# A change to a kernel

A Trainium2 kernel in Tile. Each change is traced through the code before it is run; then its result is given, and at the end why.

## The inputs

From the reference program:

~~~python
kernel_name = 'mk_flamingo_gated_d4_seqx_r8_a0c88b'
~~~

The reference program's inputs, by name, type and shape:

~~~text
x: float32 [8, 256, 128]
ctx_1024: float32 [8, 256, 128]
g_xattn: float32 [4]
g_ffn: float32 [4]
L0_xattn_random_features: float32 [8, 32]
L0_ffn_W_qkv: float32 [128, 384]
L0_ffn_b_qkv: float32 [384]
L0_ffn_W_gate: float32 [128, 8]
L0_ffn_b_gate: float32 [8]
L0_ffn_W_experts: float32 [8, 128, 128]
L0_ffn_b_experts: float32 [8, 128]
L1_xattn_Wq: float32 [128, 512]
L1_xattn_Wkv: float32 [128, 1024]
L1_xattn_Wout: float32 [512, 128]
L1_xattn_bout: float32 [128]
L1_ffn_w_router: float32 [128, 8]
L1_ffn_fc1_w: float32 [8, 128, 256]
L1_ffn_fc2_w: float32 [8, 128, 128]
L1_ffn_gate_w: float32 [128, 256]
L1_ffn_up_w: float32 [128, 256]
L1_ffn_down_w: float32 [256, 128]
L2_xattn_Wq: float32 [128, 128]
L2_xattn_bq: float32 [128]
L2_xattn_Wk: float32 [128, 128]
L2_xattn_bk: float32 [128]
L2_xattn_Wv: float32 [128, 128]
L2_xattn_bv: float32 [128]
L2_xattn_Wo: float32 [128, 128]
L2_xattn_bo: float32 [128]
L2_ffn_shared_w1: float32 [128, 512]
L2_ffn_shared_b1: float32 [512]
L2_ffn_shared_w2: float32 [512, 128]
L2_ffn_shared_b2: float32 [128]
L2_ffn_router_w: float32 [128, 8]
L2_ffn_router_b: float32 [8]
L2_ffn_exp_w1: float32 [8, 128, 512]
L2_ffn_exp_b1: float32 [8, 512]
L2_ffn_exp_w2: float32 [8, 512, 128]
L2_ffn_exp_b2: float32 [8, 128]
L3_xattn_Wq: float32 [128, 128]
L3_xattn_bq: float32 [128]
L3_xattn_Wk: float32 [128, 128]
L3_xattn_bk: float32 [128]
L3_xattn_Wv: float32 [128, 128]
L3_xattn_bv: float32 [128]
L3_xattn_Wo: float32 [128, 128]
L3_xattn_bo: float32 [128]
L3_ffn_sim_matrix: float32 [128, 16]
L3_ffn_gates: float32 [16]
L3_ffn_q_proj: float32 [16, 128, 128]
L3_ffn_k_proj: float32 [16, 128, 128]
L3_ffn_v_proj: float32 [16, 128, 128]
L3_ffn_o_proj: float32 [16, 128, 128]
~~~

## The kernel

This version passes the check below. Parts that the changes do not touch are left out, as marked.

~~~python
import math
from contextlib import ExitStack
import concourse.bass as bass
import concourse.tile as tile
from concourse import bass_isa, mybir
from concourse.masks import make_identity
from concourse._compat import with_exitstack
F32 = mybir.dt.float32
U32 = mybir.dt.uint32
AF = mybir.ActivationFunctionType
ALU = mybir.AluOpType
AX = mybir.AxisListType
P = 128
D = 128
B = 8
S = 256
NG = 4
NT = 4
W = NT * P
LN_EPS = 1e-5
LOWEST = -3.4028234663852886e38
PSUM = bass.MemoryType.PSUM
@with_exitstack
def gated_blocks_kernel(ctx: ExitStack, tc: tile.TileContext, a, out, sublayers=8):
    nc = tc.nc
    ctx.enter_context(nc.allow_non_contiguous_dma(reason="small biases"))
    const = ctx.enter_context(tc.tile_pool(name="const", bufs=1))
    wts = ctx.enter_context(tc.tile_pool(name="wts", bufs=1))
    act = ctx.enter_context(tc.tile_pool(name="act", bufs=2))
    small = ctx.enter_context(tc.tile_pool(name="small", bufs=4))
    psum = ctx.enter_context(tc.tile_pool(name="psum", bufs=2, space=PSUM))
    def cst(shape, name, dt=F32):
        return const.tile(shape, dt, tag=name, name=name)
    def wt(shape, name, tag=None):
        return wts.tile(shape, F32, tag=tag or name, name=name)
    def ps(tag):
        if tag in ("s", "t"):
            return pair()[:, 0:512]
        return psum.tile([P, 512], F32, tag=f"ps_{tag}", name=f"ps_{tag}")
    def pair():
        return psum.tile([P, 1024], F32, tag="ps_s", name="ps_s")
    def load(dst, src):
        nc.sync.dma_start(out=dst, in_=src)
    xs = []
    for g in range(NG):
        xg = cst([P, NT, D], f"x{g}")
        load(xg, a["x"].flatten_outer_dims()[g * W : (g + 1) * W, :].rearrange("(t p) d -> p t d", p=P))
        xs.append(xg)
    def big():
        return wts.tile([P, 8192], F32, tag="big", name="big")
    big0 = big()
    ctx_tok = big0[:, 0:2048].rearrange("p (n d) -> p n d", d=D)
    ctx_sq = big0[:, 2048:4096]
    for g in range(NG):
        load(
            ctx_tok[:, g * NT : (g + 1) * NT, :],
            a["ctx_1024"].flatten_outer_dims()[g * W : (g + 1) * W, :].rearrange("(t p) d -> p t d", p=P),
        )
    ident = cst([P, P], "ident")
    make_identity(nc, ident)
    ones_row = cst([1, P], "ones_row")
    nc.gpsimd.memset(ones_row, 1.0)
    ones_sq = cst([P, P], "ones_sq")
    nc.gpsimd.memset(ones_sq, 1.0)
    neg_half = cst([P, 16], "neg_half")
    nc.gpsimd.memset(neg_half, -0.5)
    keep = cst([P, P], "keep")
    nc.gpsimd.affine_select(
        out=keep, in_=ones_sq, pattern=[[1, P]], compare_op=ALU.is_ge, fill=0.0, base=0, channel_multiplier=-1
    )
    hmask = cst([P, 16], "hmask")
    nc.gpsimd.affine_select(
        out=hmask, in_=ones_sq[:, 0:16], pattern=[[-8, 16]], compare_op=ALU.is_ge, fill=0.0, base=0, channel_multiplier=1
    )
    nc.gpsimd.affine_select(
        out=hmask, in_=hmask, pattern=[[8, 16]], compare_op=ALU.is_ge, fill=0.0, base=7, channel_multiplier=-1
    )
    bmask = cst([P, 4, 9], "bmask")
    nc.gpsimd.affine_select(
        out=bmask.rearrange("p j d -> p (j d)"), in_=ones_sq[:, 0:36], pattern=[[-32, 4], [0, 9]],
        compare_op=ALU.is_ge, fill=0.0, base=0, channel_multiplier=1,
    )
    nc.gpsimd.affine_select(
        out=bmask.rearrange("p j d -> p (j d)"), in_=bmask.rearrange("p j d -> p (j d)"), pattern=[[32, 4], [0, 9]],
        compare_op=ALU.is_ge, fill=0.0, base=31, channel_multiplier=-1,
    )
    aug = cst([P, 1], "aug")
    aug4 = cst([P, 4], "aug4")
    nc.gpsimd.affine_select(
        out=aug4, in_=ones_sq[:, 0:4], pattern=[[-32, 4]], compare_op=ALU.is_equal, fill=0.0, base=-8, channel_multiplier=1
    )
    nc.vector.tensor_reduce(aug, aug4, AX.X, ALU.add)
    nmzs = [cst([P, 2, 4, 4, 32], f"nmz{i}") for i in range(2)]
    for nmz in nmzs:
        nc.gpsimd.memset(nmz, 0.0)
    iota_i = cst([P, 16], "iota_i", mybir.dt.int32)
    nc.gpsimd.iota(iota_i, pattern=[[1, 16]], base=0, channel_multiplier=0)
    iota = cst([P, 16], "iota")
    nc.gpsimd.tensor_copy(iota, iota_i)
    tgx = cst([P, 4], "tgx")
    tgf = cst([P, 4], "tgf")
    for t, n in ((tgx, "g_xattn"), (tgf, "g_ffn")):
        raw = small.tile([P, 4], F32, tag="graw", name="graw", bufs=2)
        load(raw, a[n].partition_broadcast(P))
        nc.scalar.activation(t, raw, AF.Tanh)
    def staged(src, rows, cols):
        t = act.tile([P, 384], F32, tag="stage", name="stage")
        load(t[0:rows, 0:cols], src)
        return t[0:rows, 0:cols]
    def padded(name, tag):
        t = wt([P, 16, 32], name, tag)
        nc.gpsimd.memset(t, 0.0)
        return t
    def padded_bias(src, name):
        t = wt([P, 4], name)
        nc.gpsimd.memset(t, 0.0)
        for r in range(4):
            load(t[32 * r : 32 * r + 8, :], src.rearrange("(c r d) -> r d c", r=4, d=8)[r])
        return t
    def bcast(src, name, n):
        t = wt([P, n], name)
        load(t, src.partition_broadcast(P))
        return t
    def row(src, name):
        t = wt([1, src.shape[0]], name)
        load(t, src.unsqueeze(0))
        return t
    dm_scale = 128.0 ** (-0.25)
# ... lines 129 to 133 left out
    nc.gpsimd.tensor_tensor(
        bd, hmask.unsqueeze(2).to_broadcast([P, 16, 32]), rf.unsqueeze(1).to_broadcast([P, 16, 32]), ALU.mult
    )
    hmask_n = wt([P, 16], "hmask_n")
    nc.vector.tensor_scalar_mul(hmask_n, hmask, -0.5 * dm_scale * dm_scale)
    bdh = wt([P, 16, 32], "bdh")
    nc.vector.tensor_copy(bdh, hmask_n.unsqueeze(2).to_broadcast([P, 16, 32]))
    bdf = bd.rearrange("p h m -> p (h m)")
    bdhf = bdh.rearrange("p h m -> p (h m)")
    def head_weights(wq, bq, wk, bk, wv, bv, n, tags):
        r = {}
        for w, b, k in ((wq, bq, "q"), (wk, bk, "k")):
            r["w" + k] = padded(f"w{k}{n}", tags[k])
            nc.gpsimd.tensor_copy(r["w" + k][:, :, 0:8], w.rearrange("p (h d) -> p h d", d=8))
            r["b" + k] = padded_bias(b, f"b{k}{n}")
        r["wv"] = wt([P, D], f"wv{n}")
        nc.gpsimd.tensor_copy(r["wv"], wv)
        r["bv"] = bcast(bv, f"bv{n}", D)
        return r
    def transposed(src):
        st = staged(src, P, D)
        pt = ps("m")
        nc.tensor.transpose(pt[:, 0:P], st, ident)
        t = act.tile([P, 384], F32, tag="stage", name="stage_t")
        nc.vector.tensor_copy(t[:, 0:P], pt[:, 0:P])
        return t[:, 0:P]
# ... lines 160 to 172 left out
    def layer_norm(g):
        xg = xs[g]
        st = small.tile([P, NT, 6], F32, tag="st", name="st", bufs=2)
        mv = small.tile([P, NT, 2], F32, tag="mv", name="mv", bufs=2)
# ... lines 177 to 179 left out
        ve = small.tile([P, NT], F32, tag="ve", name="ve")
        nc.vector.tensor_scalar_add(ve, mv[:, :, 1], LN_EPS)
        rstd = small.tile([P, NT], F32, tag="rstd", name="rstd")
        nc.gpsimd.tensor_tensor(rstd, ve, neg_half[:, 0:NT], ALU.pow)
        xn = act.tile([P, NT, D], F32, tag="xn", name="xn")
        pt = ps("m")
        for t in range(NT):
            nc.vector.tensor_scalar(
                xn[:, t, :], xg[:, t, :], mv[:, t, 0:1], rstd[:, t : t + 1], ALU.subtract, ALU.mult
            )
            nc.tensor.transpose(pt[:, t * P : (t + 1) * P], xn[:, t, :], ident)
        xnT = act.tile([P, W], F32, tag="xnT", name="xnT")
        nc.scalar.copy(xnT, pt)
        return xn, xnT
    def add_gated(g, t, src, gate):
        nc.vector.scalar_tensor_tensor(xs[g][:, t, :], src, gate, xs[g][:, t, :], ALU.mult, ALU.add)
    def heads_T(w, src, bias, scale, tag):
        dst = act.tile([P, 4, W], F32, tag=tag, name=tag)
        wf = w.rearrange("p h d -> p (h d)") if len(w.shape) == 3 else w
        for c in range(4):
            pp = ps("m")
            nc.tensor.matmul(pp, lhsT=wf[:, c * P : (c + 1) * P], rhs=src, start=True, stop=True)
            if bias is not None:
                nc.vector.tensor_scalar(dst[:, c, :], pp, bias[:, c : c + 1], scale, ALU.add, ALU.mult)
            elif scale != 1.0:
                nc.scalar.mul(dst[:, c, :], pp, scale)
            else:
                nc.scalar.copy(dst[:, c, :], pp)
        return dst
    def values16(w, srcT, bias, width=9):
        va = act.tile([P, 2, 16, width], F32, tag="va", name="va")
        if width > 9:
            nc.gpsimd.memset(va[:, :, :, 8:width], 0.0)
        nc.gpsimd.memset(va[:, :, :, 8:9], 1.0)
        pp = ps("m")
        for t in range(2):
# ... lines 216 to 218 left out
        for t in range(2):
            nc.vector.tensor_tensor(
                va[:, t, :, 0:8],
                pp[:, t * P : (t + 1) * P].rearrange("p (h d) -> p h d", d=8),
                bias.rearrange("p (h d) -> p h d", d=8),
                ALU.add,
            )
        return va
    def softmax_pair(sp, rounds):
        e = act.tile([P, 2, S], F32, tag="e", name="e", bufs=3)
        if not rounds:
            nm = small.tile([P, 2], F32, tag="nm", name="nm")
            nc.vector.tensor_reduce(nm, sp, AX.X, ALU.max, negate=True)
            for j in range(2):
                nc.scalar.activation(e[:, j, :], sp[:, j, :], AF.Exp, bias=nm[:, j : j + 1])
            return e
        s = act.tile([P, 2, S], F32, tag="s", name="s", bufs=2)
        nc.scalar.copy(s, sp)
        wk = act.tile([P, 2, S], F32, tag="wk", name="wk", bufs=2)
        nm = small.tile([P, 2], F32, tag="nm", name="nm")
        for j in range(2):
            for i in range(rounds):
                src = s if i == 0 else wk
                m8 = small.tile([P, 8], F32, tag="m8", name="m8")
                nc.vector.max(m8, src[:, j, :])
                if i == 0:
                    nc.gpsimd.tensor_scalar_mul(nm[:, j : j + 1], m8[:, 0:1], -1.0)
                    nc.scalar.activation(e[:, j, :], s[:, j, :], AF.Exp, bias=nm[:, j : j + 1])
                nc.vector.match_replace(wk[:, j, :], m8, src[:, j, :], LOWEST)
            nc.vector.scalar_tensor_tensor(
                e[:, j, :], wk[:, j, :], LOWEST, e[:, j, :], ALU.is_equal, ALU.mult
            )
        return e
    def transposed_pair(e, on_act):
        pt = ps("t").rearrange("p (j n q) -> p j n q", j=2, n=2)
        for j in range(2):
            for n in range(2):
                nc.tensor.transpose(pt[:, j, n, :], e[:, j, n * P : (n + 1) * P], ident)
        eT = act.tile([P, 2, 2, P], F32, tag="eT", name="eT", bufs=2)
        if on_act:
            nc.scalar.copy(eT, pt)
        else:
            nc.vector.tensor_copy(eT, pt)
        return eT
    def in_stages(items, *stages):
        held = {}
        n = len(items)
        for i in range(n + len(stages) - 1):
            for k, stage in enumerate(stages):
                if 0 <= i - k < n:
                    held[i - k] = stage(items[i - k], held.get(i - k))
            held.pop(i - len(stages) + 1, None)
    def attention(prepare, done, rows, dh, rounds):
        R = P // rows
        n_o = 4 * R if 4 * R * (dh + 1) <= 512 else 2 * R
        ready = {}
        live = {}
        def scores(it, _):
            g, bb, qc, cp, r = it
            if g not in ready:
# ... lines 279 to 291 left out
            return softmax_pair(sp, rounds)
        def turn(it, e):
            return transposed_pair(e, on_act=bool(rounds))
        def weigh(it, eT):
# ... lines 296 to 299 left out
            if r == 0 and cp == 0:
                live["o_sb"] = act.tile([P, 4 * R, dh], F32, tag="o_sb", name="o_sb")
# ... lines 302 to 313 left out
            if r == R - 1 and (cp == 1 or n_o < 4 * R):
                h0 = 0 if n_o == 4 * R else cp * n_o
                ov = o[:, 0 : n_o * (dh + 1)].rearrange("p (h d) -> p h d", d=dh + 1)
                rec = small.tile([P, 16], F32, tag="rec", name="rec")
# ... lines 318 to 331 left out
    def attention_T(prepare, done):
        n_b = 0
        for g in range(NG):
            qT, kT, vas = prepare(g)
            for bb in range(2):
                k0 = bb * S
                nmz = nmzs[n_b % 2]
                n_b += 1
                for qc in range(2):
                    q0 = k0 + qc * P
                    for cp in range(2):
                        for rp in range(2):
                            sp = pair().rearrange("p (r c k) -> p r c k", r=2, c=2)
                            for j in range(2):
                                for i in range(2):
                                    rs = slice(32 * (2 * rp + i), 32 * (2 * rp + i) + 32)
                                    nc.tensor.matmul(
                                        sp[:, i, j, :],
                                        lhsT=qT[rs, 2 * cp + j, q0 : q0 + P],
                                        rhs=kT[rs, 2 * cp + j, k0 : k0 + S],
                                        start=True,
                                        stop=True,
                                    )
                            nc.vector.tensor_reduce(
                                nmz[:, qc, 2 * cp : 2 * cp + 2, 2 * rp : 2 * rp + 2, 8].rearrange("p c r -> p r c"),
                                sp, AX.X, ALU.max, negate=True,
                            )
                pt = pair().rearrange("p (c q) -> p c q", c=4)
                for c in range(4):
                    for qc in range(2):
                        nc.tensor.transpose(
                            pt[:, c, qc * P : (qc + 1) * P], nmz[:, qc, c].rearrange("p r d -> p (r d)"), ident
                        )
                nc.vector.tensor_tensor(qT[:, :, k0 : k0 + S], qT[:, :, k0 : k0 + S], pt, ALU.add)
                oTs = []
                for cp in range(2):
                    o = ps("o").rearrange("p (c q) -> p c q", c=2)
                    for j in range(2):
                        c = 2 * cp + j
                        es = []
                        for rp in range(2):
                            sp = pair().rearrange("p (r n q) -> p r n q", r=2, n=2)
                            for n in range(2):
                                for i in range(2):
                                    rs = slice(32 * (2 * rp + i), 32 * (2 * rp + i) + 32)
                                    nc.tensor.matmul(
                                        sp[:, i, n, :],
                                        lhsT=kT[rs, c, k0 + n * P : k0 + (n + 1) * P],
                                        rhs=qT[rs, c, k0 : k0 + S],
                                        start=True,
                                        stop=True,
                                    )
                            e = act.tile([P, 2, 2, S], F32, tag="e", name="eT2", bufs=3)
                            nc.scalar.activation(e, sp, AF.Exp)
                            es.append(e)
                        for n in range(2):
                            for r in range(4):
                                nc.tensor.matmul(
                                    o[32 * r : 32 * r + 32, j, :],
                                    lhsT=vas[bb][:, n, 4 * c + r, :],
                                    rhs=es[r // 2][:, r % 2, n, :],
                                    start=(n == 0),
                                    stop=(n == 1),
                                )
                    oT = act.tile([P, 2, S], F32, tag="oT2", name="oT2", bufs=2)
                    nc.scalar.copy(oT, o)
                    oTs.append(oT)
                for qc in range(2):
                    pn = ps("m").rearrange("p (c r d) -> p c r d", c=4, r=4)
                    for c in range(4):
                        nc.tensor.transpose(
                            pn[:, c].rearrange("p r d -> p (r d)"), oTs[c // 2][:, c % 2, qc * P : (qc + 1) * P], ident
                        )
                    rec = small.tile([P, 4, 4], F32, tag="rec", name="rec")
                    nc.vector.reciprocal(rec, pn[:, :, :, 8])
                    o_sb = act.tile([P, 4, 4, 8], F32, tag="o_sb", name="o_sb")
                    nc.vector.tensor_tensor(
                        o_sb, pn[:, :, :, 0:8], rec.unsqueeze(3).to_broadcast([P, 4, 4, 8]), ALU.mult
                    )
                    done(g, 2 * bb + qc, o_sb.rearrange("p c r d -> p (c r d)"))
    def top2(lg, E):
        m8 = small.tile([P, NT, 8], F32, tag="r_m8", name="r_m8", bufs=2)
        ix = small.tile([P, NT, 8], U32, tag="r_ix", name="r_ix", bufs=2)
# ... lines 415 to 417 left out
        fx = small.tile([P, NT, 2], F32, tag="r_fx", name="r_fx", bufs=2)
        nc.vector.tensor_copy(fx, ix[:, :, 0:2])
        io = iota[:, 0:E].unsqueeze(1).to_broadcast([P, NT, E])
        one = small.tile([P, NT, E], F32, tag="r_one", name="r_one", bufs=2)
        sel = small.tile([P, NT, E], F32, tag="r_sel", name="r_sel", bufs=2)
        for k, t in ((0, one), (1, sel)):
            nc.vector.tensor_tensor(t, io, fx[:, :, k : k + 1].to_broadcast([P, NT, E]), ALU.is_equal)
        nc.vector.tensor_tensor(sel, sel, one, ALU.add)
        return sel, m8
    def per_token(v, E):
        return v.unsqueeze(2).to_broadcast([P, NT, E])
    def rt(name, E):
        return small.tile([P, NT, E], F32, tag=name, name=name, bufs=2)
    def router_logits(xnT, w, E):
        pl = ps("m")[:, 0 : NT * E].rearrange("p (t e) -> p t e", e=E)
        for t in range(NT):
            nc.tensor.matmul(pl[:, t, :], lhsT=xnT[:, t * P : (t + 1) * P], rhs=w, start=True, stop=True)
        return pl
    def exp_shifted(lg, mx, E):
        d = rt("r_d", E)
        nc.vector.tensor_tensor(d, lg, per_token(mx, E), ALU.subtract)
        ex = rt("r_ex", E)
        nc.scalar.activation(ex, d, AF.Exp)
        return ex
    def over_sum(ex, E, eps=0.0, of=None):
        sm = small.tile([P, NT], F32, tag="r_sm", name="r_sm", bufs=2)
        nc.vector.tensor_reduce(sm, ex if of is None else of, AX.X, ALU.add)
        if eps:
            nc.vector.tensor_scalar_add(sm, sm, eps)
        rc = small.tile([P, NT], F32, tag="r_rc", name="r_rc", bufs=2)
        nc.vector.reciprocal(rc, sm)
        w = rt("r_w", E)
        nc.vector.tensor_tensor(w, ex, per_token(rc, E), ALU.mult)
        return w
    def softmax_experts(lg, E):
        mx = small.tile([P, NT], F32, tag="r_mx", name="r_mx", bufs=2)
        nc.vector.tensor_reduce(mx, lg, AX.X, ALU.max)
        return over_sum(exp_shifted(lg, mx, E), E)
    def rows_of(w, E):
        pt = ps("m")
        for t in range(NT):
            nc.tensor.matmul(pt[0:E, t * P : (t + 1) * P], lhsT=w[:, t, :], rhs=ident, start=True, stop=True)
        wT = act.tile([16, W], F32, tag="wT", name="wT")
        nc.scalar.copy(wT[0:E, :], pt[0:E, :])
        return wT[0:E, :]
    def scaled_T(src, w, E):
        dst = act.tile([P, 16, P], F32, tag="xe", name="xe")
        for e0 in range(0, E, 4):
            dg = act.tile([P, 4, P], F32, tag="dg", name="dg", bufs=2)
            nc.gpsimd.tensor_tensor(
                dg,
                ident.unsqueeze(1).to_broadcast([P, 4, P]),
                w[:, e0 : e0 + 4].unsqueeze(2).to_broadcast([P, 4, P]),
                ALU.mult,
            )
            pp = ps("s")
# ... lines 474 to 477 left out
            else:
                nc.scalar.copy(ev, pp)
        return dst
    def out_proj(g, t, o_sb, chunks, w, bias, gate):
        pt = ps("t")
        for c in range(chunks):
            nc.tensor.transpose(pt[:, c * P : (c + 1) * P], o_sb[:, c * P : (c + 1) * P], ident)
        oT = act.tile([P, 512], F32, tag="oT", name="oT")
        nc.scalar.copy(oT[:, 0 : chunks * P], pt[:, 0 : chunks * P])
        po = ps("m")
        for c in range(chunks):
            nc.tensor.matmul(
                po[:, 0:D], lhsT=oT[:, c * P : (c + 1) * P], rhs=w[:, c, :], start=(c == 0), stop=False
            )
        nc.tensor.matmul(po[:, 0:D], lhsT=ones_row, rhs=bias, start=False, stop=True)
        add_gated(g, t, po[:, 0:D], gate)
    ctxT = cst([P, NG * W], "ctxT")
    hk = ps("o")
    for g in range(NG):
        pt = ps("t")
        for t in range(NT):
            nc.tensor.transpose(pt[:, t * P : (t + 1) * P], ctx_tok[:, g * NT + t, :], ident)
        sl = slice(g * W, (g + 1) * W)
        nc.vector.tensor_copy(ctxT[:, sl], pt)
        nc.scalar.activation(ctx_sq[:, sl], ctxT[:, sl], AF.Square)
        for t in range(NT):
            n = g * NT + t
            nc.tensor.matmul(
                hk[:, n * 16 : (n + 1) * 16], lhsT=ctx_sq[:, n * P : (n + 1) * P], rhs=hmask_n, start=True, stop=True
            )
    k_top = cst([P, 1], "k_top")
    nc.vector.tensor_reduce(k_top, hk[:, 0:256], AX.X, ALU.max)
    k_stab = cst([P, 1], "k_stab")
    nc.gpsimd.partition_all_reduce(k_stab, k_top, P, bass_isa.ReduceOp.max)
    nk_stab = cst([P, 1], "nk_stab")
    nc.vector.tensor_scalar_mul(nk_stab, k_stab, -1.0)
    K_EPS = 1e-4
    NC2 = 1.0 / 32.0
    def features(g):
        xn, xnT = layer_norm(g)
        sl = slice(g * W, (g + 1) * W)
        qf = act.tile([P, 4, W], F32, tag="qT", name="qf")
        kf = act.tile([P, 4, W], F32, tag="kT", name="kf")
        for c in range(4):
            cs = slice(c * P, (c + 1) * P)
            pq = ps("m")
            nc.tensor.matmul(pq, lhsT=bdf[:, cs], rhs=xnT, start=True, stop=True)
            nc.scalar.activation(qf[:, c, :], pq, AF.Exp)
            pk = ps("t")
            nc.tensor.matmul(pk, lhsT=bdf[:, cs], rhs=ctxT[:, sl], start=True, stop=False)
            nc.tensor.matmul(pk, lhsT=bdhf[:, cs], rhs=ctx_sq[:, sl], start=False, stop=True)
            nc.scalar.activation(kf[:, c, :], pk, AF.Exp, bias=nk_stab)
            nc.gpsimd.tensor_scalar(qf[:, c, :], qf[:, c, :], K_EPS, NC2, ALU.add, ALU.mult)
            nc.gpsimd.tensor_scalar(kf[:, c, :], kf[:, c, :], K_EPS, 1.0, ALU.add, ALU.mult)
        batches = []
        for bb in range(2):
            n0 = g * NT + 2 * bb
            va = act.tile([P, 2, 16, 9], F32, tag="va", name="va0")
            nc.gpsimd.memset(va[:, :, :, 8:9], 1.0)
            for t in range(2):
                nc.gpsimd.tensor_copy(
                    va[:, t, :, 0:8], ctx_tok[:, n0 + t, :].rearrange("p (h d) -> p h d", d=8)
                )
            pk = ps("m")
            ts = slice(n0 * P, (n0 + 1) * P)
            nc.tensor.matmul(pk, lhsT=ctxT[:, ts], rhs=bdf, start=True, stop=False)
            nc.tensor.matmul(pk, lhsT=ctx_sq[:, ts], rhs=bdhf, start=False, stop=True)
            kt = act.tile([P, 512], F32, tag="e", name="kt", bufs=3)
            nc.scalar.activation(kt, pk, AF.Exp, bias=nk_stab)
            nc.vector.tensor_scalar_add(kt, kt, K_EPS)
            pst = ps("t")
            for c in range(4):
                nc.tensor.matmul(
                    pst[:, c * 36 : (c + 1) * 36],
                    lhsT=kt[:, c * P : (c + 1) * P],
                    rhs=va[:, 0, 4 * c : 4 * c + 4, :].rearrange("p h d -> p (h d)"),
                    start=True,
                    stop=True,
                )
            state = act.tile([P, 4, 36], F32, tag="state", name="state")
            nc.vector.tensor_tensor(
                state,
                pst[:, 0:144].rearrange("p (c d) -> p c d", c=4),
                bmask.rearrange("p j d -> p (j d)").unsqueeze(1).to_broadcast([P, 4, 36]),
                ALU.mult,
            )
            batches.append((va, state))
        return qf, kf, batches
    feats = {}
    live0 = {}
    def masked_products(it, _):
        g, bb, qc, r = it
        if g not in feats:
            feats[g] = features(g)
        qf, kf, _ = feats[g]
        rs = slice(32 * r, 32 * r + 32)
        t = 2 * bb + qc
        tk = slice(t * P, (t + 1) * P)
        pa = ps("s").rearrange("p (c q) -> p c q", c=4)
        for c in range(4):
            nc.tensor.matmul(pa[:, c, :], lhsT=kf[rs, c, tk], rhs=qf[rs, c, tk], start=True, stop=True)
        at = act.tile([P, 4, P], F32, tag="eT", name="at", bufs=2)
        nc.vector.tensor_tensor(at, pa, keep.unsqueeze(1).to_broadcast([P, 4, P]), ALU.mult)
        return at
    def linear_out(it, at):
        g, bb, qc, r = it
        qf, _, batches = feats[g]
        va, state = batches[bb]
        t = 2 * bb + qc
        if r == 0:
            live0["o"] = ps("o")
        o = live0["o"]
        for c in range(4):
            h = 4 * c + r
            oh = o[:, h * 9 : (h + 1) * 9]
            if qc == 1:
                nc.tensor.matmul(
                    oh,
                    lhsT=qf[:, c, t * P : (t + 1) * P],
                    rhs=state[:, c, r * 9 : (r + 1) * 9],
                    start=True,
                    stop=False,
                )
            nc.tensor.matmul(oh, lhsT=at[:, c, :], rhs=va[:, qc, h, :], start=(qc == 0), stop=True)
        if r < 3:
            return
        ov = o[:, 0:144].rearrange("p (h d) -> p h d", d=9)
        den = small.tile([P, 16], F32, tag="den", name="den")
        nc.vector.tensor_copy(den, ov[:, :, 8])
        ext = small.tile([P, 16], F32, tag="ext", name="ext")
        nc.vector.tensor_single_scalar(ext, den, -1e-6, ALU.is_ge)
        nc.vector.scalar_tensor_tensor(ext, den, 1e-6, ext, ALU.is_le, ALU.mult)
        nc.vector.scalar_tensor_tensor(den, ext, 2e-6, den, ALU.mult, ALU.add)
        rec = small.tile([P, 16], F32, tag="rec", name="rec0")
        nc.vector.reciprocal(rec, den)
        o_sb = act.tile([P, 16, 8], F32, tag="o_sb", name="o_sb0")
        nc.vector.tensor_tensor(o_sb, ov[:, :, 0:8], rec.unsqueeze(2).to_broadcast([P, 16, 8]), ALU.mult)
        add_gated(g, t, o_sb.rearrange("p h d -> p (h d)"), tgx[:, 0:1])
    in_stages(
        [(g, bb, qc, r) for g in range(NG) for bb in range(2) for qc in range(2) for r in range(4)],
        masked_products,
        linear_out,
    )
    INV_SQRT8 = 1.0 / math.sqrt(8.0)
    def block0_ffn():
        wqkv = staged(a["L0_ffn_W_qkv"], P, 384)
        bqkv = a["L0_ffn_b_qkv"]
        hw = head_weights(
            wqkv[:, 0:128], bqkv[0:128], wqkv[:, 128:256], bqkv[128:256], wqkv[:, 256:384], bqkv[256:384], "0",
            {"q": "wq16", "k": "wk16"},
        )
        wg = wt([P, 8], "wg0")
        load(wg, a["L0_ffn_W_gate"])
        bg = bcast(a["L0_ffn_b_gate"], "bg0", 8)
        we = wt([P, 8, D], "we0")
        load(we, a["L0_ffn_W_experts"].rearrange("e d f -> d e f"))
        be = wt([8, D], "be0")
        load(be, a["L0_ffn_b_experts"])
        def prepare(g):
            xn, xnT = layer_norm(g)
            pl = router_logits(xnT, wg, 8)
            lg = rt("r_lg", 8)
            nc.vector.tensor_tensor(lg, pl, bg.unsqueeze(1).to_broadcast([P, NT, 8]), ALU.add)
            gate = softmax_experts(lg, 8)
            sel, _ = top2(gate, 8)
            comb = rt("r_comb", 8)
            nc.vector.tensor_tensor(comb, gate, sel, ALU.mult)
            cT = rows_of(comb, 8)
            for t in range(NT):
                xe = scaled_T(xn[:, t, :], comb[:, t, :], 8)
                po = ps("m")
                for e in range(8):
                    nc.tensor.matmul(po[:, 0:D], lhsT=xe[:, e, :], rhs=we[:, e, :], start=(e == 0), stop=False)
                nc.tensor.matmul(po[:, 0:D], lhsT=cT[:, t * P : (t + 1) * P], rhs=be, start=False, stop=True)
                add_gated(g, t, po[:, 0:D], tgf[:, 0:1])
            qT = heads_T(hw["wq"], xnT, hw["bq"], INV_SQRT8, "qT")
            kT = heads_T(hw["wk"], xnT, hw["bk"], 1.0, "kT")
            return qT, kT, [values16(hw["wv"], xnT[:, bb * S : (bb + 1) * S], hw["bv"], 32) for bb in range(2)]
        nc.vector.tensor_tensor(hw["bk"], hw["bk"], aug.to_broadcast([P, 4]), ALU.add)
        attention_T(prepare, lambda g, t, o: add_gated(g, t, o, tgf[:, 0:1]))
    def block1_xattn():
        wq = wt([P, 512], "wq1")
# ... lines 660 to 665 left out
        def prepare(g):
            xn, xnT = layer_norm(g)
            cT = ctxT[:, g * W : (g + 1) * W]
            qT = heads_T(wq, xnT, None, 0.125, "qT")
            kT = heads_T(wkv, cT, None, 1.0, "kT")
            vas = []
            for bb in range(2):
                va = act.tile([P, 2, 8, 65], F32, tag="va", name="va1")
                nc.gpsimd.memset(va[:, :, :, 64:65], 1.0)
                for n in range(2):
                    pv = ps("m")
                    t = 2 * bb + n
                    nc.tensor.matmul(
                        pv, lhsT=cT[:, t * P : (t + 1) * P], rhs=wkv[:, 512:1024], start=True, stop=True
                    )
                    nc.scalar.copy(va[:, n, :, 0:64], pv.rearrange("p (h d) -> p h d", d=64))
                vas.append(va)
            return qT, kT, vas
        attention(prepare, lambda g, t, o: out_proj(g, t, o, 4, wo, bo, tgx[:, 1:2]), 64, 64, 8)
    def block1_ffn():
        wr = wt([P, 8], "wr1")
# ... lines 687 to 697 left out
        def glu(xnT, wa, wb):
            pa, pb = ps("s"), ps("t")
            nc.tensor.matmul(pa, lhsT=wa, rhs=xnT, start=True, stop=True)
            nc.tensor.matmul(pb, lhsT=wb, rhs=xnT, start=True, stop=True)
            h = act.tile([P, W], F32, tag="e", name="h1", bufs=3)
            nc.scalar.activation(h, pa, AF.Silu)
            nc.vector.tensor_tensor(h, h, pb, ALU.mult)
            return h
        for g in range(NG):
            xn, xnT = layer_norm(g)
            pl = router_logits(xnT, wr, 8)
# ... lines 709 to 711 left out
            ex = exp_shifted(lg, m8[:, :, 0], 8)
            nc.vector.tensor_tensor(ex, ex, sel, ALU.mult)
            comb = over_sum(ex, 8)
            ct = rt("r_ct", 8)
            nc.vector.tensor_scalar_mul(ct, comb, tgf[:, 1:2])
            for e in range(9):
# ... lines 718 to 724 left out
                for t in range(NT):
                    tk = slice(t * P, (t + 1) * P)
                    for c, (h, w) in enumerate(zip(hs, ws)):
                        nc.tensor.matmul(
                            y[:, tk], lhsT=h[:, tk], rhs=w, start=(c == 0), stop=(c == len(hs) - 1)
                        )
                for t in range(NT):
                    gate = ct[:, t, e : e + 1] if e < 8 else tgf[:, 1:2]
                    add_gated(g, t, y[:, t * P : (t + 1) * P], gate)
    def context_attention(n, rounds, tags):
        hw = head_weights_t(f"L{n}_xattn", str(n), tags)
        wo = hw["wo"].unsqueeze(1)
        def prepare(g):
            xn, xnT = layer_norm(g)
            cT = ctxT[:, g * W : (g + 1) * W]
            qT = heads_T(hw["wq"], xnT, hw["bq"], INV_SQRT8, "qT")
            kT = heads_T(hw["wk"], cT, hw["bk"], 1.0, "kT")
            width = 9 if rounds else 32
            return qT, kT, [values16(hw["wv"], cT[:, bb * S : (bb + 1) * S], hw["bv"], width) for bb in range(2)]
        def done(g, t, o):
            out_proj(g, t, o, 1, wo, hw["bo"], tgx[:, n : n + 1])
        if rounds:
            attention(prepare, done, 32, 8, rounds)
        else:
            nc.vector.tensor_tensor(hw["bk"], hw["bk"], aug.to_broadcast([P, 4]), ALU.add)
            attention_T(prepare, done)
    def block2_ffn(wb):
# ... lines 752 to 766 left out
        pt = ps("m")
        nc.tensor.transpose(pt[:, 0:36], b1r, ident[0:36, 0:36])
        b1 = wt([P, 36], "b1")
        nc.vector.tensor_copy(b1, pt[:, 0:36])
        b2 = wt([9, D], "b2")
        load(b2[0:8, :], a["L2_ffn_exp_b2"])
        load(b2[8:9, :], a["L2_ffn_shared_b2"].unsqueeze(0))
        for g in range(NG):
            xn, xnT = layer_norm(g)
            pl = router_logits(xnT, wr, 8)
            lg = rt("r_lg", 8)
            nc.vector.tensor_tensor(lg, pl, br.unsqueeze(1).to_broadcast([P, NT, 8]), ALU.add)
            routing = softmax_experts(lg, 8)
            sel, _ = top2(routing, 8)
            nc.vector.tensor_tensor(sel, sel, routing, ALU.mult)
            comb = rt("r_comb", 9)
            nc.gpsimd.memset(comb[:, :, 8:9], 1.0)
# ... lines 784 to 788 left out
            for e in range(9):
                hT = act.tile([P, 4, W], F32, tag="qT" if e % 2 else "kT", name="hT")
                for c in range(4):
                    pp = ps("s")
                    wc = w1[:, e, c * P : (c + 1) * P] if e < 8 else sw1[:, c * P : (c + 1) * P]
                    nc.tensor.matmul(pp, lhsT=wc, rhs=xnT, start=True, stop=True)
                    nc.scalar.activation(hT[:, c, :], pp, AF.Gelu, bias=b1[:, 4 * e + c : 4 * e + c + 1])
                y = ps("o")
                for t in range(NT):
                    tk = slice(t * P, (t + 1) * P)
                    for c in range(4):
                        nc.tensor.matmul(
                            y[:, tk],
                            lhsT=hT[:, c, tk],
                            rhs=w2[:, e, c, :] if e < 8 else sw2[:, c, :],
                            start=(c == 0),
                            stop=(c == 3 and e < 8),
                        )
                    if e == 8:
                        nc.tensor.matmul(y[:, tk], lhsT=cT[:, tk], rhs=b2, start=False, stop=True)
                for t in range(NT):
                    add_gated(g, t, y[:, t * P : (t + 1) * P], ct[:, t, e : e + 1])
    def block3_ffn(wb):
        E = 16
# ... lines 813 to 825 left out
        pn = ps("m")
# ... lines 827 to 832 left out
        nc.scalar.activation(sg, sg, AF.Exp, scale=-1.0)
        nc.vector.tensor_scalar_add(sg, sg, 1.0)
        nc.vector.reciprocal(sg, sg)
        for g in range(NG):
            xn, xnT = layer_norm(g)
            ss = small.tile([P, NT], F32, tag="ss", name="ss", bufs=2)
            for t in range(NT):
                junk = act.tile([P, D], F32, tag="junk", name="junk")
                nc.scalar.activation(junk, xn[:, t, :], AF.Square, accum_out=ss[:, t : t + 1])
            nc.vector.tensor_scalar_max(ss, ss, 1e-24)
            xr = small.tile([P, NT], F32, tag="xr", name="xr", bufs=2)
# ... lines 844 to 849 left out
            idle = small.tile([P, NT], F32, tag="idle", name="idle", bufs=2)
# ... lines 851 to 854 left out
            gm = small.tile([P, NT], F32, tag="gm", name="gm", bufs=2)
# ... lines 856 to 860 left out
            qT = act.tile([P, W], F32, tag="qT", name="qT3")
            kT = act.tile([P, W], F32, tag="kT", name="kT3")
            va = act.tile([P, NT, D + 1], F32, tag="va", name="va3")
            nc.gpsimd.memset(va[:, :, D : D + 1], 1.0)
            for t in range(NT):
# ... lines 866 to 882 left out
                qk = act.tile([P, 256], F32, tag="oT", name="qk")
# ... lines 884 to 890 left out
            for bb in range(2):
# ... lines 892 to 905 left out
                rec = small.tile([P, 16], F32, tag="rec", name="rec3")
                nc.vector.reciprocal(rec[:, 0:2], o[:, :, D])
                o_sb = act.tile([P, 2, D], F32, tag="o_sb", name="o_sb4")
# ... lines 909 to 933 left out
_INS = [
# ... lines 935 to 944 left out
_OUTS = [((8, 256, 128), "float32")]
def kernel(**inputs):
# ... lines 947 to 953 left out
    for name in _INS:
        v = _np.ascontiguousarray(inputs[name])
        arrays[f"in_{name}_dram"] = v
        args[name] = nc.dram_tensor(f"in_{name}_dram", v.shape, _mybir.dt.from_np(v.dtype), kind="ExternalInput").ap()
    shape, dtype = _OUTS[0]
    out = nc.dram_tensor("out_0_dram", shape, _mybir.dt.from_np(_np.dtype(dtype)), kind="ExternalOutput").ap()
# ... lines 960 to 964 left out
~~~

## The check

Each version is built for the chip and then run in the instruction-level simulator with its race detector on. The run must end, and the outputs must be finite and agree with the reference within bounds. A version can fail by a data race, a semaphore race, a deadlock, NaN or inf, wrong values, a read of memory that it has not written, or a refusal by the build. The simulator fills memory that was never written with NaN and refuses most reads of bytes that still belong to an earlier tile. Tile gives a tile its slot at its first write; tiles of one tag take their slots in the order in which the code first writes them, while other ready work may be reordered; a deadlock over slots is found when the kernel is built.

## Change 1, to the kernel above

~~~diff
--- before.py
+++ after.py
@@ -74,15 +74,6 @@
     )
     nc.gpsimd.affine_select(
         out=hmask, in_=hmask, pattern=[[8, 16]], compare_op=ALU.is_ge, fill=0.0, base=7, channel_multiplier=-1
-    )
-    bmask = cst([P, 4, 9], "bmask")
-    nc.gpsimd.affine_select(
-        out=bmask.rearrange("p j d -> p (j d)"), in_=ones_sq[:, 0:36], pattern=[[-32, 4], [0, 9]],
-        compare_op=ALU.is_ge, fill=0.0, base=0, channel_multiplier=1,
-    )
-    nc.gpsimd.affine_select(
-        out=bmask.rearrange("p j d -> p (j d)"), in_=bmask.rearrange("p j d -> p (j d)"), pattern=[[32, 4], [0, 9]],
-        compare_op=ALU.is_ge, fill=0.0, base=31, channel_multiplier=-1,
     )
     aug = cst([P, 1], "aug")
     aug4 = cst([P, 4], "aug4")
@@ -523,101 +514,97 @@
             pq = ps("m")
             nc.tensor.matmul(pq, lhsT=bdf[:, cs], rhs=xnT, start=True, stop=True)
             nc.scalar.activation(qf[:, c, :], pq, AF.Exp)
-            pk = ps("t")
+            pk = ps("m")
             nc.tensor.matmul(pk, lhsT=bdf[:, cs], rhs=ctxT[:, sl], start=True, stop=False)
             nc.tensor.matmul(pk, lhsT=bdhf[:, cs], rhs=ctx_sq[:, sl], start=False, stop=True)
             nc.scalar.activation(kf[:, c, :], pk, AF.Exp, bias=nk_stab)
             nc.gpsimd.tensor_scalar(qf[:, c, :], qf[:, c, :], K_EPS, NC2, ALU.add, ALU.mult)
             nc.gpsimd.tensor_scalar(kf[:, c, :], kf[:, c, :], K_EPS, 1.0, ALU.add, ALU.mult)
-        batches = []
+        vas = []
         for bb in range(2):
             n0 = g * NT + 2 * bb
-            va = act.tile([P, 2, 16, 9], F32, tag="va", name="va0")
+            va = act.tile([P, 2, 16, 32], F32, tag="va", name="va0")
+            nc.gpsimd.memset(va[:, :, :, 8:32], 0.0)
             nc.gpsimd.memset(va[:, :, :, 8:9], 1.0)
             for t in range(2):
                 nc.gpsimd.tensor_copy(
                     va[:, t, :, 0:8], ctx_tok[:, n0 + t, :].rearrange("p (h d) -> p h d", d=8)
                 )
-            pk = ps("m")
-            ts = slice(n0 * P, (n0 + 1) * P)
-            nc.tensor.matmul(pk, lhsT=ctxT[:, ts], rhs=bdf, start=True, stop=False)
-            nc.tensor.matmul(pk, lhsT=ctx_sq[:, ts], rhs=bdhf, start=False, stop=True)
-            kt = act.tile([P, 512], F32, tag="e", name="kt", bufs=3)
-            nc.scalar.activation(kt, pk, AF.Exp, bias=nk_stab)
-            nc.vector.tensor_scalar_add(kt, kt, K_EPS)
-            pst = ps("t")
+            vas.append(va)
+        return qf, kf, vas
+    keep_4 = keep.unsqueeze(1).to_broadcast([P, 4, P])
+    def causal_weights(g, bb, c, qf, kf):
+        k0 = bb * S
+        pa = pair().rearrange("p (r q) -> p r q", r=4)
+        pb = ps("m").rearrange("p (r q) -> p r q", r=4)
+        for r in range(4):
+            rs = slice(32 * r, 32 * r + 32)
+            nc.tensor.matmul(
+                pa[:, r, :], lhsT=kf[rs, c, k0 : k0 + P], rhs=qf[rs, c, k0 : k0 + S], start=True, stop=True
+            )
+        for r in range(4):
+            rs = slice(32 * r, 32 * r + 32)
+            nc.tensor.matmul(
+                pb[:, r, :], lhsT=kf[rs, c, k0 + P : k0 + S], rhs=qf[rs, c, k0 + P : k0 + S], start=True, stop=True
+            )
+        at = act.tile([P, 3, 4, P], F32, tag="xe", name="at")
+        nc.vector.tensor_tensor(at[:, 0], pa[:, :, 0:P], keep_4, ALU.mult)
+        nc.scalar.copy(at[:, 1], pa[:, :, P:S])
+        nc.vector.tensor_tensor(at[:, 2], pb, keep_4, ALU.mult)
+        return at
+    def causal_products(va, c, at, o):
+        for r in range(4):
+            nc.tensor.matmul(
+                o[32 * r : 32 * r + 32, 0:P], lhsT=va[:, 0, 4 * c + r, :], rhs=at[:, 0, r, :], start=True, stop=True
+            )
+        for blk, n in ((1, 0), (2, 1)):
+            for r in range(4):
+                nc.tensor.matmul(
+                    o[32 * r : 32 * r + 32, P:S],
+                    lhsT=va[:, n, 4 * c + r, :],
+                    rhs=at[:, blk, r, :],
+                    start=(n == 0),
+                    stop=(n == 1),
+                )
+    def linear_out(g, bb, oTs):
+        for qc in range(2):
+            t = 2 * bb + qc
+            pn = ps("m").rearrange("p (c r d) -> p c r d", c=4, r=4)
             for c in range(4):
-                nc.tensor.matmul(
-                    pst[:, c * 36 : (c + 1) * 36],
-                    lhsT=kt[:, c * P : (c + 1) * P],
-                    rhs=va[:, 0, 4 * c : 4 * c + 4, :].rearrange("p h d -> p (h d)"),
-                    start=True,
-                    stop=True,
+                nc.tensor.transpose(
+                    pn[:, c].rearrange("p r d -> p (r d)"), oTs[c // 2][:, c % 2, qc * P : (qc + 1) * P], ident
                 )
-            state = act.tile([P, 4, 36], F32, tag="state", name="state")
-            nc.vector.tensor_tensor(
-                state,
-                pst[:, 0:144].rearrange("p (c d) -> p c d", c=4),
-                bmask.rearrange("p j d -> p (j d)").unsqueeze(1).to_broadcast([P, 4, 36]),
-                ALU.mult,
-            )
-            batches.append((va, state))
-        return qf, kf, batches
+            den = small.tile([P, 4, 4], F32, tag="den", name="den")
+            nc.vector.tensor_copy(den, pn[:, :, :, 8])
+            ext = small.tile([P, 4, 4], F32, tag="ext", name="ext")
+            nc.vector.tensor_single_scalar(ext, den, -1e-6, ALU.is_ge)
+            nc.vector.scalar_tensor_tensor(ext, den, 1e-6, ext, ALU.is_le, ALU.mult)
+            nc.vector.scalar_tensor_tensor(den, ext, 2e-6, den, ALU.mult, ALU.add)
+            rec = small.tile([P, 4, 4], F32, tag="rec", name="rec0")
+            nc.vector.reciprocal(rec, den)
+            o_sb = act.tile([P, 4, 4, 8], F32, tag="o_sb", name="o_sb0")
+            nc.vector.tensor_tensor(o_sb, pn[:, :, :, 0:8], rec.unsqueeze(3).to_broadcast([P, 4, 4, 8]), ALU.mult)
+            add_gated(g, t, o_sb.rearrange("p c r d -> p (c r d)"), tgx[:, 0:1])
     feats = {}
-    live0 = {}
-    def masked_products(it, _):
-        g, bb, qc, r = it
+    outs = {}
+    def make(it, _):
+        g, bb, c = it
         if g not in feats:
             feats[g] = features(g)
-        qf, kf, _ = feats[g]
-        rs = slice(32 * r, 32 * r + 32)
-        t = 2 * bb + qc
-        tk = slice(t * P, (t + 1) * P)
-        pa = ps("s").rearrange("p (c q) -> p c q", c=4)
-        for c in range(4):
-            nc.tensor.matmul(pa[:, c, :], lhsT=kf[rs, c, tk], rhs=qf[rs, c, tk], start=True, stop=True)
-        at = act.tile([P, 4, P], F32, tag="eT", name="at", bufs=2)
-        nc.vector.tensor_tensor(at, pa, keep.unsqueeze(1).to_broadcast([P, 4, P]), ALU.mult)
-        return at
-    def linear_out(it, at):
-        g, bb, qc, r = it
-        qf, _, batches = feats[g]
-        va, state = batches[bb]
-        t = 2 * bb + qc
-        if r == 0:
-            live0["o"] = ps("o")
-        o = live0["o"]
-        for c in range(4):
-            h = 4 * c + r
-            oh = o[:, h * 9 : (h + 1) * 9]
-            if qc == 1:
-                nc.tensor.matmul(
-                    oh,
-                    lhsT=qf[:, c, t * P : (t + 1) * P],
-                    rhs=state[:, c, r * 9 : (r + 1) * 9],
-                    start=True,
-                    stop=False,
-                )
-            nc.tensor.matmul(oh, lhsT=at[:, c, :], rhs=va[:, qc, h, :], start=(qc == 0), stop=True)
-        if r < 3:
-            return
-        ov = o[:, 0:144].rearrange("p (h d) -> p h d", d=9)
-        den = small.tile([P, 16], F32, tag="den", name="den")
-        nc.vector.tensor_copy(den, ov[:, :, 8])
-        ext = small.tile([P, 16], F32, tag="ext", name="ext")
-        nc.vector.tensor_single_scalar(ext, den, -1e-6, ALU.is_ge)
-        nc.vector.scalar_tensor_tensor(ext, den, 1e-6, ext, ALU.is_le, ALU.mult)
-        nc.vector.scalar_tensor_tensor(den, ext, 2e-6, den, ALU.mult, ALU.add)
-        rec = small.tile([P, 16], F32, tag="rec", name="rec0")
-        nc.vector.reciprocal(rec, den)
-        o_sb = act.tile([P, 16, 8], F32, tag="o_sb", name="o_sb0")
-        nc.vector.tensor_tensor(o_sb, ov[:, :, 0:8], rec.unsqueeze(2).to_broadcast([P, 16, 8]), ALU.mult)
-        add_gated(g, t, o_sb.rearrange("p h d -> p (h d)"), tgx[:, 0:1])
-    in_stages(
-        [(g, bb, qc, r) for g in range(NG) for bb in range(2) for qc in range(2) for r in range(4)],
-        masked_products,
-        linear_out,
-    )
+        return causal_weights(g, bb, c, *feats[g][0:2])
+    def weigh0(it, at):
+        g, bb, c = it
+        if c % 2 == 0:
+            outs["o"] = ps("o").rearrange("p (c q) -> p c q", c=2)
+            outs.setdefault((g, bb), [])
+        causal_products(feats[g][2][bb], c, at, outs["o"][:, c % 2, :])
+        if c % 2 == 1:
+            oT = act.tile([P, 2, S], F32, tag="oT2", name="oT2", bufs=2)
+            nc.scalar.copy(oT, outs["o"])
+            outs[(g, bb)].append(oT)
+        if c == 3:
+            linear_out(g, bb, outs[(g, bb)])
+    in_stages([(g, bb, c) for g in range(NG) for bb in range(2) for c in range(4)], make, weigh0)
     INV_SQRT8 = 1.0 / math.sqrt(8.0)
     def block0_ffn():
         wqkv = staged(a["L0_ffn_W_qkv"], P, 384)
~~~

### Trace

1. The diff, hunk by hunk.
- Hunk 1 removes `bmask` and its two GpSimd `affine_select` writes.
- Hunk 2a moves `pk` in `features` from `ps("t")` (tag `ps_s`) to `ps("m")` (tag `ps_m`).
- Hunk 2b widens `va` (tag `va`) to `[P, 2, 16, 32]`, adds a zero memset of columns 8:32, and removes `kt`, `pst` and `state`.
- Hunk 2c adds `causal_weights`: `pa` from `pair()` as `[P, 4, 256]`, `pb` from `ps("m")` as `[P, 4, 128]`, and `at` as `[P, 3, 4, 128]` under tag `xe`.
- Hunk 2d adds `causal_products`, which writes `o[32r:32r+32, 0:P]` and `o[32r:32r+32, P:S]` in a `ps_o` tile.
- Hunk 2e rewrites `linear_out` with transposes into `pn` (tag `ps_m`) and `den`, `ext`, `rec` as `[P, 4, 4]`.
- Hunk 2f adds `make` and `weigh0` over items `(g, bb, c)`, with `oT` under tag `oT2`, `bufs=2`.

2. `bmask` had one printed reader, the product into `state`, and that reader goes with it. `ones_sq` is still written by its memset before `keep` and `hmask` read it.

3. Space. `va` becomes 2·16·32·4 = 4096 bytes per partition. The tag already holds `va1` at 2·8·65·4 = 4160 bytes, so the slot does not grow. `at` is 3·4·128·4 = 6144 bytes, under the 8192 of `xe` in `scaled_T`. In PSUM, `ps_s` takes 2 slots of 2 banks, `ps_m` 2 banks and `ps_o` 2 banks, 8 in total as before.

4. `pq` and `pk` now share tag `ps_m` with two slots. For c = 0, `pq` is freed by the Exp into `qf[:, 0, :]`, and `pk` by the Exp into `kf[:, 0, :]`. Neither Exp needs a later tile of the tag, so the rotation only tightens.

5. Banks of `pa`. The view `"p (r q) -> p r q", r=4` of 1024 fp32 columns gives 256 columns per r, and a bank holds 512.
- r = 0: columns 0:256, first bank, operands `kf[0:32]`, `qf[0:32]`.
- r = 1: columns 256:512, first bank, operands on partitions 32:64.
- r = 2: columns 512:768, second bank, operands on partitions 64:96.
- r = 3: columns 768:1024, second bank, operands on partitions 96:128.

Each `lhsT` is 32 × 128, so each matmul writes all 128 output partitions, all four quadrants. The start partition of the operands sets the row tile, so r = 0 and r = 1 are different row tiles writing one bank and the same quadrants, back to back on TensorE.

6. Does anything keep those two writes apart? The Trainium skill, "TensorE: Matmul & The Clock Gate", states that matmuls start and end in program order, but also that matmuls in distinct row groups run concurrently, starting about 4 ns apart. Program order therefore does not separate them in time. The Trainium skill, "PSUM — Partial Sum Buffer", states that different row tiles may not access one bank at the same time, that software must synchronise them, and that such writes into one bank and quadrant raise the collision error from 4 fp32 columns upward. These write 256 columns. Both matmuls sit on one engine, write disjoint columns and read operands already complete, so no data dependency lies between them. Tile gives two TensorE instructions queue order only. The loop `for r in range(4)` holds nothing but the matmul. The pair r = 0, 1 conflicts in the first bank and the pair r = 2, 3 in the second.

7. A comparison with the removed code shows what was lost. `masked_products` fixed `rs` for a whole tile: its four matmuls `pa[:, c, :]` all used one row tile. `attention_T` views its pair as `"p (r c k) -> p r c k", r=2, c=2`, so row tile i owns bank i with its 512 columns. The new `pa` breaks that layout.

8. Banks of `pb`. One bank of 512 columns, 128 per r: columns 0:128, 128:256, 256:384, 384:512, with operands on partitions 0, 32, 64, 96. All four row tiles write one bank over all quadrants with nothing between them. This is the same conflict, four ways. It first occurs for item (0, 0, 0), right behind the `pa` matmuls, and repeats on all 32 items up to (3, 1, 3).

9. Readers of `pa`. VectorE reads `pa[:, :, 0:P]` and ScalarE reads `pa[:, :, P:S]`, both spanning both banks. These are two engines on one tile, and Tile serialises same-bank pairs of different engines within a tensor, which closes this one. Each VectorE product has one PSUM input and `keep_4` from SBUF, which is legal.

10. Accumulation in `o`. For c = 0, `o` is columns 0:256 of the bank. The first loop writes columns 0:128 of quadrant r with `start=True, stop=True`. Block (1, 0) then writes columns 128:256 with `start=True`, which clears the bits of that quadrant and leaves the finished data. Block (2, 1) adds with `start=False` onto bits just set. Each r is its own quadrant, since M = 32. For c = 1, columns 256:512 repeat this after the c = 0 groups have closed. K is 128 here, so these are column tiles on disjoint quadrants, which may share a bank. All 512 columns on 128 partitions are written before `nc.scalar.copy(oT, outs["o"])`.

11. Values. `at[:, 0]` is keys 0:128 against queries 0:128, masked by `keep` (query index minus key index at least 0). `at[:, 1]` is the same keys against queries 128:256, unmasked. `at[:, 2]` is keys 128:256 against queries 128:256, masked. Head `4 * c + r` uses feature rows 32r:32r+32 of chunk c, as before. After the transposes, `pn[:, c, r, 8]` is the ones column and 0:8 the values, and `(c r d)` flattens in head order. `va` is fully written: 0:8 by copies, 8:32 by the zero memset, then column 8 set to 1.0 by a later write to the same partitions.

12. Slots under `in_stages`. At trip i = 8, `make((1, 0, 0))` is traced before `weigh0((0, 1, 3))`. `features(1)` needs two `va` slots, held by group 0 until its `causal_products` finish. `weigh0((0, 1, 3))` needs `at` of item 7, already made, and the `ps_o` tile opened at c = 2; none of it depends on group 1's `va`. `causal_weights` of item 8 reads only `qf` and `kf`, whose tags have two slots. The `pn` tiles of group 0 come after group 1's `pb` in tag `ps_m`; that `pb` is freed by the write of `at[:, 2]`, whose `xe` slot was released by item 6. `oT2` holds two tiles per batch, both read by `linear_out` before the next batch writes. No cycle closes among these tags.

13. Weighing. Space, slots, accumulation bits and values hold in steps 2 to 4 and 9 to 12. The one fault is in steps 6 and 8: matmuls from different row tiles write one PSUM bank with only queue order between them, on every schedule, from the first item on. A refusal at build time is not shown by any printed line. The forecast is a data race reported as a PSUM bank conflict, first between `pa[:, 0, :]` and `pa[:, 1, :]`.

Verdict before the run: it fails with a data race (chance of passing: 6 in 100).

### Result

The version failed with a data race.

~~~text
PsumBankConflict: PSUM bank conflict (core 0): PE WRITE(ps_s_269) and the earlier PE WRITE(ps_s_269) both use PSUM bank 2, partitions 0-31, and nothing orders them: the earlier instruction is PE instruction #49 and engine PE is only synchronized with PE instructions through #45. PSUM collision: two Tensor Engine matmuls from different row tiles (stationary operands at SBUF partitions 0 and 32, tiling mode 32x128) write the same PSUM bank quadrant (partitions 0-127 and 0-127) without ordering. The PE array runs different row tiles of one tiling mode concurrently; on trn2 this is NRT error 1004 (PSUM_COLLISION) at 4 or more fp32 columns per matmul and silently wrong sums at 1-2 columns.
Prior Instruction I-271 :  PE Matmult wait:S[Pool_49]>=40 out=[dt.float32@ps_s_269_set:[[1024, 128], [1, 256]]] in=[dt.float32@qf_221_set:[[2048, 32], [1, 256]], dt.float32@kf_222_set:[[2048, 32], [1, 128]]] start_tensor_calc=True stop_tensor_calc=True tile_size=(32, 128) tile_position=(0, 0) 
Current Instruction I-272 :  PE Matmult out=[dt.float32@ps_s_269_set+256:[[1024, 128], [1, 256]]] in=[dt.float32@qf_221_set+65536:[[2048, 32], [1, 256]], dt.float32@kf_222_set+65536:[[2048, 32], [1, 128]]] start_tensor_calc=True stop_tensor_calc=True tile_size=(32, 128) tile_position=(32, 0) 
~~~

## Trying a fix

Steps 6 to 8 already found it: I-271 and I-272 are `pa[:, 0, :]` and `pa[:, 1, :]`, columns 0 and +256 of `ps_s_269`, row tiles 0 and 32, both in bank 2. `pb` repeats it, so each row tile needs its own bank.

~~~diff
--- before.py
+++ after.py
@@ -533,23 +533,26 @@
             vas.append(va)
         return qf, kf, vas
-    keep_4 = keep.unsqueeze(1).to_broadcast([P, 4, P])
+    keep_2 = keep.unsqueeze(1).to_broadcast([P, 2, P])
     def causal_weights(g, bb, c, qf, kf):
         k0 = bb * S
-        pa = pair().rearrange("p (r q) -> p r q", r=4)
-        pb = ps("m").rearrange("p (r q) -> p r q", r=4)
-        for r in range(4):
-            rs = slice(32 * r, 32 * r + 32)
-            nc.tensor.matmul(
-                pa[:, r, :], lhsT=kf[rs, c, k0 : k0 + P], rhs=qf[rs, c, k0 : k0 + S], start=True, stop=True
-            )
-        for r in range(4):
-            rs = slice(32 * r, 32 * r + 32)
-            nc.tensor.matmul(
-                pb[:, r, :], lhsT=kf[rs, c, k0 + P : k0 + S], rhs=qf[rs, c, k0 + P : k0 + S], start=True, stop=True
-            )
         at = act.tile([P, 3, 4, P], F32, tag="xe", name="at")
-        nc.vector.tensor_tensor(at[:, 0], pa[:, :, 0:P], keep_4, ALU.mult)
-        nc.scalar.copy(at[:, 1], pa[:, :, P:S])
-        nc.vector.tensor_tensor(at[:, 2], pb, keep_4, ALU.mult)
+        for rp in range(2):
+            pa = pair().rearrange("p (r q) -> p r q", r=2)
+            for i in range(2):
+                rs = slice(32 * (2 * rp + i), 32 * (2 * rp + i) + 32)
+                nc.tensor.matmul(
+                    pa[:, i, 0:S], lhsT=kf[rs, c, k0 : k0 + P], rhs=qf[rs, c, k0 : k0 + S], start=True, stop=True
+                )
+                nc.tensor.matmul(
+                    pa[:, i, S : S + P],
+                    lhsT=kf[rs, c, k0 + P : k0 + S],
+                    rhs=qf[rs, c, k0 + P : k0 + S],
+                    start=True,
+                    stop=True,
+                )
+            hs = slice(2 * rp, 2 * rp + 2)
+            nc.vector.tensor_tensor(at[:, 0, hs], pa[:, :, 0:P], keep_2, ALU.mult)
+            nc.scalar.copy(at[:, 1, hs], pa[:, :, P:S])
+            nc.vector.tensor_tensor(at[:, 2, hs], pa[:, :, S : S + P], keep_2, ALU.mult)
         return at
     def causal_products(va, c, at, o):
~~~

Each row tile owns a bank and fills 384 of its 512 columns; its second `start=True` clears bits only, after a closed group. Two `pair()` tiles per item use the two `ps_s` slots, reused after their readers. PSUM stays at 8 banks, and `ps_m` loses `pb`. All of `at` is still written, and nothing reads columns 384:512. The remaining risk is a later fault that the early stop hid, which looks small. Chance of passing: 90 in 100.

The patched version passed the check.

The run confirms that one bank per row tile closes the fault; the patched version was not run on a chip. The patch cures it and keeps what the change set out to do. The `pa` and `pb` regroupings were not run apart, so neither is proven alone. Each item now fills both `ps_s` slots, where the change used one. The words "each row tile needs its own bank" above are too strong: an order between the writes of two row tiles, beyond queue order, would also keep them apart in one bank.

## Why change 1 failed

The rule comes from the Trainium skill, "PSUM — Partial Sum Buffer": different row tiles must not write one bank and quadrant at the same time, and software has to keep them apart. By that page a chip would return error 1004, since each write is far wider than 4 columns (not run on a chip). Before the change, `masked_products` was protected by one fixed `rs` per tile.

The trace in hindsight. The forecast was right. Steps 5 and 6 decided it and named the reported pair. The `pb` conflict of step 8 was never reported, since the run stopped at `pa`; the patched version has no `pb`.

Three slips, none bearing on the outcome. Step 2, "one printed reader": two, since the second `affine_select` reads `bmask` in place. Step 12, "reads only `qf` and `kf`": it also reads `keep_4`. Step 12, "The `pn` tiles of group 0 come after group 1's `pb`": true for batch (0, 1); those of (0, 0) are traced at trip 4.

Step 2 rested on left-out lines for other readers, and step 9 on Tile's bank tracking; the passing run bears out both for the patched version. The first result settles step 13's doubt: the build accepted the kernel.

To carry over. When matmuls of different row tiles of one tiling mode write slices of one PSUM tile, convert each slice to its 512-column bank and its output quadrants, and check that no two row tiles share both unless something beyond queue order orders their writes.
